# A change to a kernel

A Trainium2 kernel in Tile. Each change is traced through the code before it is run; then its result is given, and at the end why.

## The inputs

From the reference program:

~~~python
kernel_name = 'mk_conv_preact_d2_conv_nchw32_f4a4f8'
def setup_inputs(seed: int = 0):
    np.random.seed(seed)
    _w = jnp.asarray
    def _rec_inputs():
        import jax
        import jax.numpy as jnp
        _gk = jax.random.key(seed)
        x = 0.007807 + 0.1251 * jax.random.normal(jax.random.fold_in(_gk, 1), (32, 32, 128, 128), jnp.float32)
        return x
    x = _rec_inputs()
    def _L0_conv_setup():
        import jax, jax.numpy as jnp
        import numpy as np
        NUM_ITER = 5
        B_S, C, N_C = (32, 32, 128)
        key = jax.random.key(seed)
        X = jax.random.normal(key, (B_S, C, N_C, N_C), dtype=jnp.float32)
        A = jnp.einsum('bcij,bckj->bcik', X, X) / N_C
        A = A + 0.001 * jnp.eye(N_C, dtype=jnp.float32)
        return {'A': A}
    _L0_conv_all = _L0_conv_setup()
    _L0_conv_in = {k: v for k, v in _L0_conv_all.items() if k in ()}
    del _L0_conv_all
    def _L1_conv_setup():
        import jax, jax.numpy as jnp
        import numpy as np
        M1 = 32
        M2 = 32
        key = jax.random.key(seed)
        k1, k2, k3 = jax.random.split(key, 3)
        in_ch, out_ch = (32, 32)
        scale = 1.0 / (in_ch * out_ch)
        x = jax.random.normal(k1, (8, in_ch, 256, 256), dtype=jnp.float32)
        weights1 = scale * jax.random.uniform(k2, (in_ch, out_ch, M1, M2), dtype=jnp.float32)
        weights2 = scale * jax.random.uniform(k3, (in_ch, out_ch, M1, M2), dtype=jnp.float32)
        return {'x': x, 'weights1': weights1, 'weights2': weights2}
    _L1_conv_all = _L1_conv_setup()
    _L1_conv_in = {k: v for k, v in _L1_conv_all.items() if k in ('weights1', 'weights2', )}
    del _L1_conv_all
    return {
        "x": x,
        "L1_conv_weights1": _L1_conv_in["weights1"],
        "L1_conv_weights2": _L1_conv_in["weights2"],
    }
~~~

## The kernel

This version passes the check below.

~~~python
from contextlib import ExitStack
import concourse.bass as bass
import concourse.tile as tile
from concourse import mybir
from concourse.masks import make_identity
from concourse._compat import with_exitstack
F32 = mybir.dt.float32
AF = mybir.ActivationFunctionType
ALU = mybir.AluOpType
AX = mybir.AxisListType
PSUM = bass.MemoryType.PSUM
DRAM = bass.MemoryType.DRAM
P = 128
B = 32
C = 32
G = 16
LANES, LESS = 9, 5
FAR, NEAR = 27 / 9, 25 / 5
GROUPS = (20, 7, 3, 2)
QA = 3 + 12 ** (1 / 3)
QR = 2 * QA - 9
QD = 39 / QA
MS = 1 / QR
EYE = QD * MS * MS
QF = EYE / (36 / 16)
EYE_V = 3 * MS
EYE_Q = 36 / 39 * MS
QS = 16 / 39 * MS
TURNED = QS / MS
FIRST = GROUPS[0] - 1
MORE = FIRST * 8 + 6
NB = 8
EPS = 1e-5
K = 64
KK = 16
L = 32
T_FW = slice(0, 64)
T_FH = slice(64, 192)
T_IH = slice(192, 320)
T_IW = slice(320, 576)
T_COLS = 576
class InOrder:
    def __init__(self, tc):
        self.tensor, self.vector, self.scalar, self.gpsimd, self.sync = (
            Engine(tc, getattr(tc.nc, n)) for n in ("tensor", "vector", "scalar", "gpsimd", "sync")
        )
class Engine:
    def __init__(self, tc, engine):
        self.tc, self.engine = tc, engine
    def __getattr__(self, name):
        issue = getattr(self.engine, name)
        def issued(*args, **kw):
            return self.tc.keep_in_program_order(issue(*args, **kw))
        return issued
@with_exitstack
def conv_preact_kernel(
    ctx: ExitStack,
    tc: tile.TileContext,
    x: bass.AP,
    xt_in: bass.AP,
    xs_in: bass.AP,
    wk: bass.AP,
    table: bass.AP,
    out: bass.AP,
):
    nc = InOrder(tc)
    const = ctx.enter_context(tc.tile_pool(name="const", bufs=1))
    dram = ctx.enter_context(tc.tile_pool(name="dram", bufs=1, space=DRAM))
    tab = const.tile([P, T_COLS], F32, name="tab")
    nc.sync.dma_start(out=tab, in_=table)
    ident = const.tile([P, P], F32, name="ident")
    make_identity(tc.nc, ident)
    eye1 = const.tile([P, 1, P], F32, name="eye")
    nc.vector.tensor_scalar_mul(eye1[:, 0, :], ident, EYE)
    eye = eye1.to_broadcast([P, 4, P])
    eyes = []
    for n, f in (("v", EYE_V), ("q", EYE_Q), ("p", EYE_V * TURNED)):
        e = const.tile([P, 1, P], F32, name=f"eye_{n}")
        nc.vector.tensor_scalar_mul(e[:, 0, :], ident, f)
        eyes.append(e.to_broadcast([P, 4, P]))
    eye_v, eye_q, eye_p = eyes
    avg_mean = const.tile([P, P], F32, name="avg_mean")
    nc.vector.memset(avg_mean, -1.0 / 512)
    avg_v = const.tile([P, 1], F32, name="avg_v")
    nc.vector.memset(avg_v, 0.5 / (P * P))
    avg_0 = const.tile([P, 1], F32, name="avg_0")
    nc.vector.memset(avg_0, -P * P / 256)
    mid = [dram.tile([P, C, P], F32, name=f"mid{b}", tag=f"mid{b}") for b in range(B)]
    xs, od = [], []
    for i, n in enumerate(GROUPS):
        few = n <= NB
        shape = [KK // 2, P, n, 64] if few else [KK, P, B, 32]
        if i == len(GROUPS) - 1:
            od.append(dram.tile([4, KK, 16 * n, 64], F32, name=f"od{i}", tag=f"od{i}"))
            continue
        xs.append(dram.tile(shape, F32, name=f"xs{i}", tag=f"xs{i}"))
        shape = [KK, 4, 32, 8 * C] if few else [KK, 4, B, L * C]
        od.append(dram.tile(shape, F32, name=f"od{i}", tag=f"od{i}"))
    where = [(i, b) for i, n in enumerate(GROUPS) for b in range(n)]
    stp = ctx.enter_context(tc.tile_pool(name="stp", bufs=4))
    up = ctx.enter_context(tc.tile_pool(name="up", bufs=1))
    sp = ctx.enter_context(tc.tile_pool(name="sp", bufs=1))
    small = ctx.enter_context(tc.tile_pool(name="small", bufs=1))
    sets = ctx.enter_context(tc.tile_pool(name="sets", bufs=1))
    ps8 = ctx.enter_context(tc.tile_pool(name="ps8", bufs=8, space=PSUM))
    first = ExitStack()
    early = first.enter_context(tc.tile_pool(name="early", bufs=1, side="right"))
    modes = inv = None
    diags, plain = [], []
    def change():
        nonlocal modes, inv, early
        first.close()
        early = None
        modes = ctx.enter_context(tc.tile_pool(name="modes", bufs=1, side="right"))
        inv = ctx.enter_context(tc.tile_pool(name="inv", bufs=1, side="right"))
        for i in range(2):
            diags.append(modes.tile([P, 2048], F32, name=f"diag{i}"))
            plain.append(modes.tile([P, 1024], F32, name=f"plain{i}"))
    tail = False
    def page(name):
        return modes.tile([P, 1024], F32, tag="page", name=name, bufs=3)
    def bank():
        return ps8.tile([P, 4, P], F32, tag="ps", name="ps")
    def warm(n):
        ps = bank()
        for _ in range(n):
            nc.tensor.matmul(ps, ident, tab[:, 0:512], start=True, stop=True)
    def root(v, n, s):
        s0 = small.tile([P, n], F32, tag="root_0", name="root_0")
        nc.scalar.activation(s0, v, AF.Sqrt)
        yield
        q = small.tile([P, n], F32, tag="root_1", name="root_1")
        nc.vector.reciprocal(q, s0)
        nc.vector.tensor_mul(q, q, v)
        nc.vector.tensor_tensor(q, q, s0, ALU.add)
        nc.vector.tensor_scalar_mul(s, q, 0.5)
    def moments(st, ms, tag):
        n = st.shape[1]
        f = st.rearrange("p g (e t) -> p g e t", t=3)
        nc.vector.tensor_reduce(ms, f[:, :, :, 1], AX.X, ALU.add)
        yield from pause
        pm = bank()[:, 0, 0:n]
        nc.tensor.matmul(pm, avg_mean, ms, start=True, stop=True)
        nm = small.tile([P, n], F32, tag=f"{tag}_nm", name=f"{tag}_nm", bufs=2)
        nc.vector.tensor_scalar_mul(nm, pm, 2.0)
        d = small.tile([P, n, 2], F32, tag=f"{tag}_d", name=f"{tag}_d")
        nc.vector.tensor_tensor(
            d, f[:, :, :, 1], nm[:, :, None].to_broadcast([P, n, 2]), ALU.add
        )
        nc.vector.tensor_mul(d, d, d)
        nc.vector.scalar_tensor_tensor(d, d, 128.0, f[:, :, :, 2], ALU.mult, ALU.add)
        return nm, d
    pause = (None, None)
    def kept(issued):
        return issued
    def prep(bs, made):
        n = len(bs)
        nc_, ng = n * C, n * G
        first_b = bs[0]
        st = small.tile([P, ng, 6], F32, tag="a_st", name=f"a_st{first_b}", bufs=2)
        tiles = []
        parts = [(b, i) for b in bs for i in range(C // 4)]
        ahead = 3 if first_b else 8
        def load(k):
            b, i = parts[k]
            if first_b or i < 4:
                t = stp.tile([P, 2, 2 * P], F32, tag="xs", name=f"xs{b}_{i}")
            else:
                t = four("turn", True).rearrange("p (j c) x -> p j (c x)", j=2)
            src = xs_in[b, :, 2 * i : 2 * i + 2].rearrange("p g h c -> p g (h c)")
            kept(nc.scalar.dma_start(out=t, in_=src))
            tiles.append(t)
        for k in range(ahead):
            load(k)
        yield
        for k in range(len(parts)):
            for j in range(2):
                nc.vector.bn_stats(st[:, 2 * k + j, :], tiles[k][:, j, :])
            yield
            if k + ahead < len(parts):
                load(k + ahead)
        ms = small.tile([P, ng], F32, tag="a_ms", name=f"a_ms{first_b}")
        nm, d = yield from moments(st, ms, "a")
        yield from pause
        pq = bank()[:, 0, 0:nc_]
        nc.tensor.matmul(pq, avg_mean, d.rearrange("p g c -> p (g c)"), start=True, stop=True)
        if not first_b:
            warm(5)
        v = small.tile([P, nc_ + ng], F32, tag="a_v", name=f"a_v{first_b}")
        nc.vector.tensor_scalar_mul(v[:, 0:nc_], pq, -512 / (P * P))
        yield
        vg = small.tile([P, ng], F32, tag="a_vg", name=f"a_vg{first_b}")
        nc.vector.tensor_reduce(
            vg, v[:, 0:nc_].rearrange("p (g c) -> p g c", c=2), AX.X, ALU.add
        )
        nc.vector.tensor_scalar(v[:, nc_:], vg, 0.5, EPS, ALU.mult, ALU.add)
        yield
        s = small.tile([P, nc_ + ng], F32, tag="a_r_s", name=f"a_r_s{first_b}", bufs=2)
        yield from root(v, nc_ + ng, s)
        iv = small.tile([P, nc_ + ng], F32, tag="a_inv", name=f"a_inv{first_b}")
        nc.vector.reciprocal(iv, s)
        yield
        sc = small.tile([P, nc_], F32, tag="a_sc", name=f"a_sc{first_b}", bufs=2)
        nc.vector.tensor_scalar_mul(sc, iv[:, 0:nc_], MS / P)
        off = small.tile([P, ng, 2], F32, tag="a_off", name=f"a_off{first_b}", bufs=2)
        nc.vector.tensor_tensor(
            off,
            sc.rearrange("p (g c) -> p g c", c=2),
            nm[:, :, None].to_broadcast([P, ng, 2]),
            ALU.mult,
        )
        off = off.rearrange("p g c -> p (g c)")
        sn = small.tile([P, nc_], F32, tag="a_t_s", name=f"a_t_s{first_b}", bufs=3)
        for k, b in enumerate(bs):
            g, c = slice(k * G, k * G + G), slice(k * C, k * C + C)
            made[b] = (nm[:, g], sc[:, c], off[:, c], sn[:, c])
        yield
        nn = small.tile([P, ng, 2], F32, tag="a_d", name=f"a_n{first_b}")
        nc.vector.tensor_tensor(
            nn,
            s[:, 0:nc_].rearrange("p (g c) -> p g c", c=2),
            iv[:, nc_:, None].to_broadcast([P, ng, 2]),
            ALU.mult,
        )
        nn = nn.rearrange("p g c -> p (g c)")
        for far in sorted({is_far(b) for b in bs}):
            of = [k for k, b in enumerate(bs) if is_far(b) == far]
            c = slice(of[0] * C, of[-1] * C + C)
            f = EYE_Q * QS if far else EYE * QF
            nc.vector.tensor_scalar_mul(nn[:, c], nn[:, c], P * (1.5 / f) ** 2)
        yield
        yield from root(nn, nc_, sn)
        yield
    rooms = dict(b=(4, 6), xt=(10, 5), x=(3, 2), r=(4, 0), v=(3, 2), w=(3, 2), q=(4, 2))
    rooms.update(my=(4, 3), mb=(2, 4), t=(3, 2), y4=(2, 2), turn=(0, 4))
    turns = dict.fromkeys(rooms, 0)
    def four(tag, more):
        n, m = rooms[tag]
        shape = [P, 4, 2, P] if tag == "my" else [P, 4, P]
        if more:
            turns[tag] += 1
            if turns[tag] % (n + m) >= n:
                return early.tile(shape, F32, tag=tag + "_early", name=tag, bufs=m)
        return sets.tile(shape, F32, tag=tag, name=tag, bufs=n)
    def taken(ps, tag, more, f=1.0):
        t = four(tag, more)
        if f == 1.0:
            nc.scalar.copy(t, ps)
        else:
            nc.scalar.mul(t, ps, f)
        return t
    def plus(ps, f, t, tag, more):
        s = four(tag, more)
        nc.vector.scalar_tensor_tensor(s, ps, f, t, ALU.mult, ALU.add)
        return s
    def blocks(t):
        return t.rearrange("p c x -> p (c x)").rearrange("p (a c j) -> p a c j", a=4, c=4)
    def minus(eye, m, t):
        nc.gpsimd.tensor_tensor(t, eye, m, ALU.subtract)
        return t
    def products(lhsT, rhs):
        ps = bank()
        for j in range(4):
            nc.tensor.matmul(ps[:, j, :], lhsT[:, j], rhs[:, j], start=True, stop=True)
        return ps
    def transposed(t):
        ps = bank()
        for j in range(4):
            nc.tensor.transpose(ps[:, j, :], t[:, j, :], ident)
        return ps
    def is_far(b):
        return 0 < b < FIRST
    def has_more(b, g):
        return b * (C // 4) + g < MORE
    raw = {}
    def fetch(b, g):
        queue = nc.sync if is_far(b) else nc.scalar
        xt, t = four("xt", has_more(b, g)), four("b", has_more(b, g))
        kept(queue.dma_start(out=t, in_=x[b, :, 4 * g : 4 * g + 4, :]))
        kept(queue.dma_start(out=xt, in_=xt_in[b, :, 4 * g : 4 * g + 4, :]))
        raw[b, g] = xt, t
    norms = []
    def staged(b, g, nm, sc, off, sn):
        m = four("x", has_more(b, g))
        xt, mb = raw.pop((b, g))
        def on_scalar(t, x, offset, scale, c):
            c = slice(c, c + 1)
            kept(
                nc.scalar.activation(t, x, AF.Identity, bias=offset[:, c], scale=scale[:, c])
            )
        for j in range(4):
            c = 4 * g + j
            if j < 2 or not is_far(b):
                kept(
                    nc.gpsimd.tensor_scalar(
                        m[:, j, :],
                        xt[:, j, :],
                        nm[:, c // 2 : c // 2 + 1],
                        sc[:, c : c + 1],
                        ALU.add,
                        ALU.mult,
                    )
                )
            else:
                on_scalar(m[:, j, :], xt[:, j, :], off, sc, c)
            on_scalar(mb[:, j, :], mb[:, j, :], off, sc, c)
            yield
        v = minus(eye_v, mb, four("v", True)) if is_far(b) else None
        ready.append((xt, m, mb, v))
        yield
    def near_quartic(m, mb, more):
        v = plus(m, -QA * MS, products(mb, m), "v", more)
        yield
        r = four("r", more)
        nc.gpsimd.tensor_tensor(r, mb, eye, ALU.add)
        yield
        w = plus(transposed(v), 1.0, r, "w", more)
        yield from rest
        q = plus(products(v, w), QF / (16 * MS**4), eye, "q", more)
        yield from rest
        return q
    def turned(ps, more):
        t = four("turn", more)
        nc.vector.transpose(blocks(t), ps.rearrange("p c (i b) -> p b c i", b=4))
        return t
    def away(t):
        held = dram.tile([P, 512], F32, name="turn", tag="turn", bufs=12)
        kept(nc.sync.dma_start(out=held, in_=t.rearrange("p c x -> p (c x)")))
        return held
    def back(held, tag, more):
        t = four(tag, more)
        src = held.rearrange("(a i) (b x) -> (i b) a x", a=4, b=4)
        into = t.rearrange("p c x -> p (c x)").rearrange("p (a x) -> p a x", a=4)
        kept(nc.sync.dma_start(out=into, in_=src))
        return t
    def by_rows(t):
        return blocks(t).rearrange("p a c j -> p c a j")
    def far_quartic(m, mb, v, f, later, more):
        ps = products(m, mb)
        held = away(turned(ps, more))
        if later:
            yield
        nc.vector.scalar_tensor_tensor(v, ps, 1 / (9 * MS), v, ALU.mult, ALU.add)
        if not later:
            yield
        minus(eye_q, m, m)
        yield
        w = back(held, "w", more)
        yield
        yield from rest
        q = plus(products(v, by_rows(w)), 9 / (39 * MS**2 * f**2), m, "q", more)
        yield from rest
        return q
    rest = (None, None)
    def newton(g, sn, xt, m, mb, v, far, more):
        qf, et, eye_t = (QS, EYE_Q, eye_q) if far else (QF, EYE, eye)
        if far:
            q = yield from far_quartic(m, mb, v, 1.0, False, more)
        else:
            q = yield from near_quartic(m, mb, more)
        my = four("my", more)
        y = my[:, :, 0, :]
        nc.scalar.mul(y, products(q, mb if far else m), 1 / (MS * qf))
        yield from rest
        m = my[:, :, 1, :]
        ps = products(y, q) if far else products(q, y)
        if far:
            held = away(turned(ps, more))
            yield
            nc.scalar.mul(m, ps, MS / qf)
            yield
            mb = back(held, "mb", more)
            yield from rest
            yield from rest
            v = four("r", more)
            form = "p c (a j) -> p c a j"
            minus(eye_p.rearrange(form, a=4), by_rows(mb), v.rearrange(form, a=4))
            q = yield from far_quartic(m, by_rows(mb), v, TURNED, True, more)
            w, y4 = four("t", more), four("y4", more)
            nc.scalar.mul(w, products(q, by_rows(mb)), 1 / (MS * qf * TURNED))
            ps = products(q, y)
            for j in range(4):
                c = 4 * g + j
                nc.scalar.mul(y4[:, j, :], ps[:, j, :], sn[:, c : c + 1])
        else:
            nc.scalar.mul(m, ps, MS / qf)
            yield from rest
            mb = taken(transposed(m), "mb", more)
            yield from rest
            q = yield from near_quartic(m, mb, more)
            both = [bank().rearrange("p (j k) x -> p j k x", k=2) for _ in range(2)]
            for j in range(4):
                nc.tensor.matmul(both[j // 2][:, j % 2], q[:, j], my[:, j], start=True, stop=True)
            w, y4 = four("t", more), four("y4", more)
            for h in range(2):
                nc.scalar.mul(w[:, 2 * h : 2 * h + 2, :], both[h][:, :, 1, :], 1 / (MS * qf))
            for j in range(4):
                c = 4 * g + j
                nc.scalar.mul(y4[:, j, :], both[j // 2][:, j % 2, 0, :], sn[:, c : c + 1])
        yield from rest
        t = plus(products(w, q), -0.5 * et / (1.5 * qf), eye_t, "t", more)
        yield from rest
        ps = products(y4, t) if far else products(t, y4)
        nc.vector.tensor_tensor(xt, ps, xt, ALU.add)
        if not todo and lanes.count(None) == LANES - 1:
            warm(2)
        yield
    folds = {}
    settled = []
    def settle(b, g, st, xt):
        kept(nc.sync.dma_start(out=mid[b][:, 4 * g : 4 * g + 4, :], in_=xt))
        if g % 2 == 0:
            folds[b, g // 2] = sets.tile([P, 8, P], F32, tag="fold", name=f"fold{b}_{g}", bufs=3)
        f = folds[b, g // 2][:, 4 * (g % 2) : 4 * (g % 2) + 4, :]
        for half, op in enumerate((ALU.add, ALU.subtract)):
            nc.gpsimd.tensor_tensor(
                f[:, :, 64 * half : 64 * half + 64], xt[:, :, 0:64], xt[:, :, 64:128], op
            )
        for j in range(2):
            at = 8 * (g // 2 % 2) + 4 * (g // 4) + 2 * (g % 2) + j
            nc.vector.bn_stats(
                st[:, at, :], xt[:, 2 * j : 2 * j + 2, :].rearrange("p c h -> p (c h)")
            )
        settled.append(rounds)
        yield
    def forward(b, q, u):
        yield
        fs = [folds.pop((b, 2 * q + i)) for i in range(2)]
        ps = bank()
        out = ps.rearrange("p j x -> p (j x)").rearrange("p (c h) -> p c h", h=64)
        cos, sin = (slice(T_FW.start + 32 * i, T_FW.start + 32 * i + 32) for i in range(2))
        for i in (1, 0):
            rows = slice(64 * i + 32, 64 * i + 64)
            kept(
                nc.tensor.matmul(
                    out[rows, :, 1:64], tab[:, sin], fs[i][:, :, 65:128], start=True, stop=True
                )
            )
            rows = slice(64 * i, 64 * i + 32)
            kept(
                nc.tensor.matmul(out[rows], tab[:, cos], fs[i][:, :, 0:64], start=True, stop=True)
            )
        for i in (1, 0):
            rows = slice(64 * i + 32, 64 * i + 64)
            kept(
                nc.tensor.matmul(
                    out[rows, :, 0], tab[:, cos], fs[i][:, :, 64], start=True, stop=True
                )
            )
        nc.vector.transpose(
            u[:, q].rearrange("p c a l -> p (c a l)"), ps.rearrange("p j x -> p (j x)")
        )
        yield
    scales = {}
    def summed(b, st):
        mq = small.tile([P, 2, G], F32, tag="b_mq", name=f"b_mq{b}")
        _, d = yield from moments(st, mq[:, 0, :], "b")
        yield
        nc.vector.tensor_reduce(mq[:, 1, :], d, AX.X, ALU.add)
        wide = small.tile([P, 2, G, 2], F32, tag="b_wide", name=f"b_wide{b}")
        nc.vector.tensor_copy(wide, mq[:, :, :, None].to_broadcast([P, 2, G, 2]))
        wide = wide.rearrange("p k g c -> p k (g c)")
        yield from pause
        pv = bank()[:, 0, :]
        for i in range(4):
            rows = slice(C * i, C * i + C)
            nc.tensor.matmul(pv[rows, 0:1], wide[:, 1, :], avg_v, start=True, stop=True)
        nc.tensor.matmul(pv[0:C, 1:2], wide[:, 0, :], avg_0, start=True, stop=True)
        v = small.tile([P, 2], F32, tag="b_v", name=f"b_v{b}")
        nc.vector.tensor_scalar(v[:, 0:1], pv[:, 0:1], 1.0, EPS, ALU.mult, ALU.add)
        nc.vector.tensor_copy(v[0:C, 1:2], pv[0:C, 1:2])
        yield
        s = small.tile([P, 3], F32, tag="b_r", name=f"b_r{b}")
        nc.scalar.activation(s[:, 0:1], v[:, 0:1], AF.Sqrt)
        yield
        nc.vector.reciprocal(s[:, 1:2], s[:, 0:1])
        nc.vector.tensor_scalar(
            s[:, 2:3], v[:, 0:1], s[:, 1:2], s[:, 1:2], ALU.mult, ALU.mult
        )
        nc.vector.tensor_scalar(s[:, 2:3], s[:, 2:3], -0.5, 1.5, ALU.mult, ALU.add)
        r = small.tile([P, 1], F32, tag="b_inv", name=f"b_inv{b}")
        nc.vector.tensor_mul(r, s[:, 1:2], s[:, 2:3])
        scales[b] = v, r
        yield
    def spectrum(b, u):
        uv = u.rearrange("p q c a (t e l) -> p a e t (q c) l", e=2, l=4)
        ps = [bank() for _ in range(2)]
        for a in range(2):
            for i in range(2):
                for e in range(2):
                    rows = slice(64 * i, 64 * i + 64)
                    nc.tensor.matmul(
                        ps[i][64 * e : 64 * e + 64, 0:2, :],
                        tab[rows, T_FH.start + a * K : T_FH.start + (a + 1) * K],
                        uv[rows, a, e],
                        start=(a == 0),
                        stop=(a == 1),
                    )
        z = sp.tile([P, 4, P], F32, tag="sp", name="z", bufs=2)
        for i in range(2):
            nc.scalar.copy(
                z.rearrange("p t (l i c) -> p t l i c", i=2, c=G)[:, :, :, i, :],
                ps[i].rearrange("p a x -> p (a x)")[:, 0:256].rearrange(
                    "p (t c l) -> p t l c", c=G, l=4
                ),
            )
        yield
        v, r = scales.pop(b)
        ps = transposed(z)
        spec = sp.tile([P, 4, P], F32, tag="sp", name=f"spec{b}", bufs=2)
        spec = spec.rearrange("p a x -> p (a x)").rearrange("p (k q t) -> p k q t", q=4, t=8)
        nc.scalar.activation(
            spec.rearrange("p k q t -> p t (k q)"),
            ps.rearrange("p t (e k) -> p (t e) k", e=2),
            AF.Identity,
            scale=r,
        )
        yield
        nc.vector.scalar_tensor_tensor(
            spec[0:C, 0, 0, 0:1], v[0:C, 1:2], r[0:C], spec[0:C, 0, 0, 0:1], ALU.mult, ALU.add
        )
        yield
        i, j = where[b]
        if i == len(xs):
            for e, t in enumerate(diags):
                for l4 in range(4):
                    rows = slice(32 * l4, 32 * l4 + 32)
                    copy = nc.scalar.copy if l4 % 2 else nc.vector.tensor_copy
                    copy(
                        t.rearrange("p (m b l f) -> p m b l f", b=2, l=4, f=4)[rows, :, j, l4, :],
                        spec[rows, 8 * e : 8 * e + 8].rearrange("p k q (h f) -> p (k q h) f", f=4),
                    )
            if tail:
                warm(2)
            yield
            return
        kept(
            nc.sync.dma_start(
                out=xs[i][:, :, j, :].rearrange("k p m -> p k m"),
                in_=spec.rearrange("p (k e) q t -> p k (e q t)", e=KK // xs[i].shape[0]),
            )
        )
        yield
    def wide_products(i):
        n = GROUPS[i]
        wts = [t.rearrange("p (l q t o) -> p l q t o", l=4, q=4, t=4) for t in diags]
        xks = [t.rearrange("p (b m) -> p b m", b=B) for t in plain]
        def load(step):
            kk, h = divmod(step, 2)
            for l4 in range(4):
                rows = slice(32 * l4, 32 * l4 + 32)
                kept(nc.sync.dma_start(out=wts[h][rows, l4], in_=wk[kk, rows, h]))
            if not h:
                kept(nc.sync.dma_start(out=xks[kk % 2][:, 0:n, :], in_=xs[i][kk, :, 0:n, :]))
        def store(kk, om):
            kept(
                nc.sync.dma_start(
                    out=od[i][kk].rearrange("q b x -> (q b) x"),
                    in_=om,
                )
            )
        for t in diags + plain:
            nc.gpsimd.memset(t, 0.0)
        load(0)
        load(1)
        done = None
        for step in range(2 * KK):
            yield
            kk, h = divmod(step, 2)
            wt, xk = wts[h], xks[kk % 2]
            if not h:
                om = page(f"om{i}_{kk}")
            pm = bank()
            for t in range(4):
                for q in range(4):
                    nc.tensor.matmul(
                        pm[32 * q : 32 * q + 32, t, :],
                        xk[:, :, 8 * q + 4 * h + t],
                        wt[:, :, q, t, :],
                        start=True,
                        stop=True,
                    )
            nc.scalar.copy(
                om.rearrange("p (o l) -> p o l", l=L)[:, :, 16 * h : 16 * h + 16],
                pm.rearrange("p t (l o) -> p o (t l)", l=4),
            )
            if done and not h:
                store(*done)
            if h:
                done = kk, om
            if step + 2 < 2 * KK:
                load(step + 2)
        store(*done)
        yield
    def small_products(i):
        n = GROUPS[i]
        parts = [slice(32 * q, 32 * q + 4 * n) for q in range(4)] if n < NB else [slice(0, P)]
        size = 4 * n * 64
        xks = [
            t[:, size * j : size * j + size].rearrange("p (b m) -> p b m", m=64)
            for t in diags
            for j in range(2048 // size)
        ]
        wts = [t.rearrange("p (e q t o) -> p e q t o", e=2, q=4, t=4) for t in plain]
        def load_weights(kk):
            kept(nc.sync.dma_start(out=wts[kk % len(wts)], in_=wk[kk]))
        def load_spectra(k2):
            for l4 in range(4):
                rows = slice(32 * l4, 32 * l4 + 32)
                kept(
                    nc.sync.dma_start(
                        out=xks[k2 % len(xks)][rows, n * l4 : n * l4 + n, :],
                        in_=xs[i][k2, rows, 0:n, :],
                    )
                )
        def store(k2, om):
            for rows in parts:
                kept(
                    nc.sync.dma_start(
                        out=od[i][2 * k2 : 2 * k2 + 2].rearrange("e q b x -> (q b) e x")[rows],
                        in_=om.rearrange("p (e x) -> p e x", e=2)[rows],
                    )
                )
        for t in diags:
            nc.gpsimd.memset(t, 0.0)
        for kk in range(2):
            load_weights(kk)
        for k2 in range(len(xks)):
            load_spectra(k2)
        done = None
        for kk in range(KK):
            yield
            if kk % 2:
                yield
            k2, e = divmod(kk, 2)
            wt, xk = wts[kk % len(wts)], xks[k2 % len(xks)]
            if not e:
                pm = bank()
            for t in range(8):
                for q in range(4):
                    nc.tensor.matmul(
                        pm[32 * q : 32 * q + 4 * n, 2 * e + t // 4, 32 * (t % 4) : 32 * (t % 4) + 32],
                        xk[:, :, 32 * e + 8 * q + t],
                        wt[:, t // 4, q, t % 4, :],
                        start=True,
                        stop=True,
                    )
            if kk + len(wts) < KK:
                load_weights(kk + len(wts))
            if done and not e:
                store(*done)
            if e:
                om = page(f"om{i}_{k2}")[:, 0:512]
                for j, rows in enumerate(parts):
                    copy = nc.vector.tensor_copy if j % 2 else nc.scalar.copy
                    copy(om[rows], pm.rearrange("p a x -> p (a x)")[rows])
                done = k2, om
                if k2 + len(xks) < KK // 2:
                    load_spectra(k2 + len(xks))
        store(*done)
        if i == len(GROUPS) - 2:
            for t in diags:
                nc.gpsimd.memset(t, 0.0)
            for kk in range(2):
                load_weights(kk)
        yield
    def last_products(i):
        for e in range(2):
            load_input(B - GROUPS[i], e)
        for kk in range(KK):
            if kk % 4 == 0:
                yield
                om = page(f"om{i}_{kk}").rearrange("p (f s o) -> p s f o", f=4, s=8)
            if kk % 2 == 0:
                pm = bank()
            for h in range(2):
                if kk < 2:
                    wt = plain[kk][:, 512 * h : 512 * h + 512].rearrange("p (q x) -> p q x", q=4)
                else:
                    wt = late_wts[2 * kk - 4 + h]
                for q in range(4):
                    m = 8 * (kk % 8) + 2 * q + h
                    nc.tensor.matmul(
                        pm[32 * q : 32 * q + 32, 2 * (kk % 2) + h, :],
                        diags[kk // 8][:, 32 * m : 32 * m + 32],
                        wt[:, q, :],
                        start=True,
                        stop=True,
                    )
            if kk % 2:
                half = kk % 4 // 2
                copy = nc.vector.tensor_copy if half else nc.scalar.copy
                copy(
                    om[:, 4 * half : 4 * half + 4], pm.rearrange("p s (f o) -> p s f o", f=4)
                )
            if kk % 4 == 3:
                for f in range(4):
                    queue = nc.scalar if f % 2 else nc.sync
                    kept(
                        queue.dma_start(
                            out=od[i][f, kk - 3 : kk + 1].rearrange("k r x -> r k x"),
                            in_=om[f::4, :, f, :].rearrange("p (k h) o -> p k (h o)", h=2),
                        )
                    )
        warm(9)
        yield
    def weights():
        kinds = [("b", 2)] * 3 + [("x", 2), ("b", 4), ("x", 4), ("x", 10)]
        kinds += [("my", 11)] * 2 + [("r", 12)] * 3 + [("mb", 15)] * 2 + [("v", 15)] * 2
        kinds += [("w", 16)] * 2 + [("my", 16), ("r", 17), ("v", 18)] + [("q", 19)] * 3
        first = B * C // 4 - 10
        spare = []
        for half in range(4, 2 * KK):
            while not spare:
                if kinds and kinds[0][1] <= len(steps_of_last):
                    t = four(kinds.pop(0)[0], False)
                elif len(settled) > first and settled[first] < rounds - 4:
                    t = four("xt", False)
                    first += 1
                else:
                    yield
                    continue
                spare.extend([t] if len(t.shape) == 3 else [t[:, :, k, :] for k in range(2)])
            t = spare.pop(0)
            late_wts.append(t)
            kept(
                nc.sync.dma_start(
                    out=t, in_=wk[half // 2, :, half % 2].rearrange("p q t o -> p q (t o)")
                )
            )
            yield
    obs = {}
    yts = {}
    def load_products(b):
        if b < B and b not in obs:
            g, n = where[b]
            few = GROUPS[g] <= NB
            ob = page(f"or{b}") if few else inv.tile([P, 1024], F32, tag="ob", name=f"ob{b}", bufs=2)
            if g == len(GROUPS) - 1:
                pass
            elif few:
                src, dst = od[g][:, :, n : 4 * GROUPS[g] : GROUPS[g], :].rearrange("k q l x -> (k q) l x"), "p (l x) -> p l x"
            else:
                src, dst = od[g][:, :, n, :].rearrange("k q x -> (k q) x"), "p (l x) -> p (l x)"
            if g == len(GROUPS) - 1:
                src = od[g].rearrange("f k (q b l) x -> b f k q (l x)", q=4, l=4)[n]
                src, dst = src.rearrange("f k q x -> (k q) f x"), "p (l x) -> p l x"
            for e in range(2):
                kept(nc.sync.dma_start(out=ob[64 * e : 64 * e + 64].rearrange(dst, l=4), in_=src))
            obs[b] = ob
    def load_input(b, e):
        if b >= B or (b, e) in yts:
            return
        yts[b, e] = []
        for i in range(2):
            o = 16 * e + 8 * i
            turn = len(yts) + i
            if len(settled) == B * C // 4 and not folds and turn % 3 == 2:
                y = sets.tile([P, 8, P], F32, tag="fold", name=f"yt{b}_{o}", bufs=3)
            else:
                y = inv.tile([P, 8, P], F32, tag="yt", name=f"yt{b}_{o}", bufs=6)
            kept(nc.sync.dma_start(out=y, in_=mid[b][:, o : o + 8, :]))
            yts[b, e].append(y)
    stores = []
    def store():
        while stores:
            b, o, y = stores.pop(0)
            kept((nc.scalar if tail else nc.sync).dma_start(out=out[b, :, o : o + 8, :], in_=y))
    sums = []
    holding = []
    def unfold():
        while sums:
            b, o, y, d = sums.pop(0)
            engine = nc.vector if tail and o % 16 else nc.gpsimd
            for half, op in enumerate((ALU.subtract, ALU.add)):
                yh = y[:, :, 64 * half : 64 * half + 64]
                engine.tensor_tensor(yh, yh, d, op)
            stores.append((b, o, y))
    placed = {}
    def place(b):
        if GROUPS[where[b][0]] > NB:
            placed[b] = obs[b]
            return
        ob = placed[b] = inv.tile([P, 1024], F32, tag="ob", name=f"ob{b}", bufs=2)
        if where[b][0] == len(GROUPS) - 1:
            for h, copy in enumerate((nc.scalar.copy, nc.vector.tensor_copy)):
                copy(
                    ob.rearrange("p (o h f l) -> p h o f l", h=2, f=4, l=4)[:, h],
                    obs[b].rearrange("p (f l h o) -> p h o f l", f=4, l=4, h=2)[:, h],
                )
        else:
            nc.scalar.copy(
                ob.rearrange("p (o t l) -> p o t l", t=8, l=4),
                obs[b].rearrange("p (l t o) -> p o t l", l=4, t=8),
            )
    def inverse(b):
        more = where[b][1] < GROUPS[where[b][0]] - 1
        if b not in placed:
            load_products(b)
            if tail and more:
                load_products(b + 1)
            load_input(b, 0)
            yield
            place(b)
            if not tail:
                yield
        ob = placed.pop(b).rearrange("p (e j m) -> p e j m", e=2, j=4)
        if more:
            load_products(b + 1)
        pg = [bank() for _ in range(2)]
        for j in range(4):
            for e in range(2):
                rows = slice(64 * e, 64 * e + 64)
                nc.tensor.matmul(
                    pg[e][:, j, :], ob[rows, e, j, :], tab[rows, T_IH], start=True, stop=True
                )
        gts = []
        for e in range(2):
            gts.append(inv.tile([P, 4, P], F32, tag="gt", name=f"gt{b}_{e}", bufs=3))
            nc.scalar.copy(gts[e], pg[e])
        if tail and more:
            place(b + 1)
        store()
        load_input(b, 1)
        unfold()
        yield
        for e in range(2):
            store()
            py = [bank().rearrange("p j x -> p (j x)") for _ in range(4)]
            py = [p.rearrange("p (c x) -> p c x", c=4) for p in py]
            cos, sin = (slice(T_IW.start + P * i, T_IW.start + P * i + P) for i in range(2))
            for table, h in ((cos, slice(0, 65)), (sin, slice(65, 128))):
                for i in range(4):
                    rows = slice(32 * i, 32 * i + 32)
                    nc.tensor.matmul(
                        py[i][:, :, h],
                        tab[rows, table],
                        gts[e][rows, :, h],
                        start=True,
                        stop=True,
                    )
            d = page(f"d{b}_{e}").rearrange("p (c h) -> p c h", h=64)
            for i in range(2):
                for j in range(2):
                    n = 2 * (1 - i) + j
                    nc.scalar.copy(d[:, 4 * n : 4 * n + 4, :], py[n][:, :, 64:128])
                for j in range(2):
                    y = yts[b, e][i][:, 4 * j : 4 * j + 4, :]
                    y = y.rearrange("p c (s h) -> p c s h", s=2)
                    half = py[2 * i + j][:, :, None, 0:64].to_broadcast([P, 4, 2, 64])
                    nc.vector.tensor_tensor(y, half, y, ALU.add)
                unfold()
                sums.append((b, 16 * e + 8 * i, yts[b, e][i], d[:, 8 * i : 8 * i + 8, :]))
                if not i:
                    holding.append(b)
                    yield
                    holding.pop()
                    store()
            if e and more:
                load_input(b + 1, 0)
                if b + 1 not in placed:
                    place(b + 1)
            yield
        if not more:
            unfold()
            yield
            store()
    made = {}
    preps = []
    posts = []
    specs = []
    prods = []
    backs = []
    def step(queue):
        while queue and next(queue[0], queue) is queue:
            queue.pop(0)
    late_wts = []
    steps_of_last = []
    loads = []
    rounds = 0
    lanes = [None] * LANES
    due = 0
    todo = [(b, g) for b in range(B) for g in range(C // 4)]
    fetches = list(todo)
    stages = list(todo)
    ready = []
    ended = {}
    def stage():
        b, g = stages.pop(0)
        if g == 0:
            while b not in made:
                step(preps)
        while coming and (b, g) >= coming[0][0]:
            preps.append(prep(coming.pop(0)[1], made))
        norms.append(staged(b, g, *made[b]))
        if fetches:
            fetch(*fetches.pop(0))
    def end(b, g, xt):
        if g == 0:
            u = up.tile([P, 2, 8, 2, L], F32, tag="u", name=f"u{b}")
            st = small.tile([P, G, 6], F32, tag="b_st", name=f"b_st{b}", bufs=2)
            ended[b] = (u, st)
        u, st = ended[b]
        posts.append(settle(b, g, st, xt))
        if g == C // 4 - 1:
            posts.append(then(summed(b, st)))
        if g % 4 == 3:
            posts.append(forward(b, g // 4, u))
        if g == C // 4 - 1:
            posts.append(last(b, u))
    def then(following):
        specs.append(following)
        return
        yield
    def last(b, u):
        specs.append(spectrum(b, u))
        i, n = where[b]
        if n == GROUPS[i] - 1:
            specs.append(follow(i))
        return
        yield
    def follow(i):
        if i == len(GROUPS) - 1:
            prods.append(last_products(i))
        else:
            prods.append((small_products if GROUPS[i] <= NB else wide_products)(i))
        backs.append(finish(prods))
        for b in range(B):
            if where[b][0] == i:
                backs.append(inverse(b))
        yield
    def finish(queue):
        while queue:
            yield
    preps.append(prep([0], made))
    step(preps)
    coming = [((0, 0), [1])] + [((b - 2, 4 if b < FIRST else 2), [b, b + 1]) for b in range(2, B, 2)]
    fetch(*fetches.pop(0))
    stage()
    fetch(*fetches.pop(0))
    while todo or any(lanes) or posts or specs or prods or backs:
        tail = not todo and not any(lanes)
        if early and len(settled) >= MORE:
            change()
        for i in range(LANES):
            step(norms)
            step(loads)
            far = todo and is_far(todo[0][0])
            under_way = [is_far(lane[0]) for lane in lanes if lane]
            room = far or under_way.count(False) + 0.6 * under_way.count(True) < LESS
            if lanes[i] is None and todo and room and rounds >= due:
                due = max(due, rounds - 1) + (FAR if far else NEAR)
                while norms:
                    step(norms)
                b, g = todo.pop(0)
                xt = ready[0][0]
                lanes[i] = (b, g, xt, newton(g, made[b][3], *ready.pop(0), far, has_more(b, g)))
                if stages:
                    stage()
                if not todo:
                    loads.append(weights())
            if lanes[i] is not None:
                b, g, xt, steps = lanes[i]
                if (b, g) == (B - 1, C // 4 - 1):
                    steps_of_last.append(rounds)
                if next(steps, lanes) is lanes:
                    lanes[i] = None
                    end(b, g, xt)
            if i == 1 and (early or rounds % 2):
                step(preps)
            if i == 2 or tail:
                step(specs)
            if i == 3 or tail:
                step(posts)
            turn = rounds % 10 in (0, 3, 7)
            if i == 0 and not turn or tail:
                step(prods)
            if i == 0 and (turn or holding) or tail and not (posts or specs):
                step(backs)
        rounds += 1
def _order():
    import numpy as np
    return np.concatenate([np.arange(65), np.arange(127, 64, -1)])
def _table():
    import numpy as np
    k = np.concatenate([np.arange(32), np.arange(96, 128)]).reshape(4, KK).T.reshape(K)
    n = _order()
    row = 2 * np.pi * (np.outer(n, k) % P) / P
    col = 2 * np.pi * (np.outer(n, np.arange(L)) % P) / P
    t = np.zeros((P, T_COLS))
    t[:, T_FW] = np.concatenate([np.cos(col), np.sin(col)], 1)
    half = np.concatenate([np.cos(row), -np.sin(row)], 1)[0:64]
    half[0] = np.concatenate([k % 2 == 0, k % 2 == 1])
    half = half.reshape(2, 32, 2, K).transpose(2, 1, 0, 3).reshape(64, P)
    t[:, T_FH] = np.tile(half, (2, 1))
    half = np.concatenate([np.cos(row)[0:64], np.sin(row)[0:64]])
    half[0], half[64] = k % 2 == 0, -(k % 2)
    t[:, T_IH] = np.tile(half.T, (2, 1))
    t[:, T_IW] = np.tile(np.concatenate([np.cos(col).T, np.sin(col).T], 1) / (P * P), (4, 1))
    return t.astype(np.float32)
_OUT = (B, P, C, P)
def kernel(**inputs):
    import numpy as np
    import concourse.bacc as bacc
    from concourse.bass_utils import run_bass_kernel_spmd
    nc = bacc.Bacc("TRN2", target_bir_lowering=False, num_devices=1)
    order = _order()
    x = np.asarray(inputs["x"])[:, :, order][..., order]
    w = np.stack([np.asarray(inputs[f"L1_conv_weights{i}"]) for i in (1, 2)])
    w = w.reshape(2, 2, 2, 8, 2, 4, 4, 2, KK, 2, 4, 4)
    w = w.transpose(8, 11, 2, 1, 3, 9, 0, 7, 10, 4, 6, 5)
    arrays = {
        "in_x": np.ascontiguousarray(x.transpose(0, 2, 1, 3)),
        "in_xs": np.ascontiguousarray(
            x.transpose(0, 3, 1, 2).reshape(B, P, G, 2, P).transpose(0, 1, 2, 4, 3)
        ),
        "in_xt": np.ascontiguousarray(x.transpose(0, 3, 1, 2)),
        "in_wk": np.ascontiguousarray(w).reshape(KK, P, 2, 4, 4, C),
        "in_table": _table(),
    }
    aps = {
        n: nc.dram_tensor(n, a.shape, mybir.dt.from_np(a.dtype), kind="ExternalInput").ap()
        for n, a in arrays.items()
    }
    args = [aps[f"in_{n}"] for n in ("x", "xt", "xs", "wk", "table")]
    args.append(nc.dram_tensor("out", _OUT, F32, kind="ExternalOutput").ap())
    with tile.TileContext(nc) as tc:
        conv_preact_kernel(tc, *args)
    r = run_bass_kernel_spmd(nc, [arrays], core_ids=[0])
    out = np.empty((B, C, P, P), np.float32)
    out[:, :, order[:, None], order[None, :]] = r.results[0]["out"].transpose(0, 2, 3, 1)
    return out
~~~

## The check

Each version is built for the chip and then run in the instruction-level simulator with its race detector on. The run must end, and the outputs must be finite and agree with the reference within bounds. A version can fail by a data race, a semaphore race, a deadlock, NaN or inf, wrong values, a read of memory that it has not written, or a refusal by the build. The simulator fills memory that was never written with NaN and refuses most reads of bytes that still belong to an earlier tile. Tile gives a tile its slot at its first write; tiles of one tag take their slots in the order in which the code first writes them, while other ready work may be reordered; a deadlock over slots is found when the kernel is built.

## Change 1, to the kernel above

~~~diff
--- before.py
+++ after.py
@@ -667,6 +667,8 @@
     def last_products(i):
         for e in range(2):
             load_input(B - GROUPS[i], e)
+        negative.append(four("y4", False).rearrange("p c x -> p (c x)"))
+        nc.scalar.mul(negative[0][:, 0:256], tab[:, T_IW], -1.0)
         for kk in range(KK):
             if kk % 4 == 0:
                 yield
@@ -768,6 +770,7 @@
             kept((nc.scalar if tail else nc.sync).dma_start(out=out[b, :, o : o + 8, :], in_=y))
     sums = []
     holding = []
+    negative = []
     def unfold():
         while sums:
             b, o, y, d = sums.pop(0)
@@ -822,8 +825,41 @@
             place(b + 1)
         store()
         load_input(b, 1)
+        if negative and more:
+            load_input(b + 1, 0)
+            load_input(b + 1, 1)
         unfold()
         yield
+        if where[b][0] == len(GROUPS) - 1:
+            for e in range(2):
+                py = [bank().rearrange("p c (s h) -> p c s h", s=2) for _ in range(4)]
+                minus_t, plus_t = negative[0][:, 0:256], tab[:, T_IW]
+                parts = [(minus_t, P, 0, 65, 63), (plus_t, P, 1, 65, 63)]
+                parts += [(minus_t, 0, 0, 64, 1), (plus_t, 0, 1, 64, 1)]
+                quads = [slice(32 * i, 32 * i + 32) for i in range(4)]
+                for i, rows in enumerate(quads):
+                    both = gts[e][rows, :, None, 0:64].to_broadcast([32, 4, 2, 64])
+                    nc.tensor.matmul(py[i], plus_t[rows, 0:P], both, start=True, stop=False)
+                for t, at, s, h, n in parts:
+                    for i, rows in enumerate(quads):
+                        nc.tensor.matmul(
+                            py[i][:, :, s, h % 64 : h % 64 + n],
+                            t[rows, at : at + P],
+                            gts[e][rows, :, h : h + n],
+                            start=False,
+                            stop=(h == 64 and s == 1),
+                        )
+                for i in range(4):
+                    y = yts[b, e][i // 2][:, 4 * (i % 2) : 4 * (i % 2) + 4, :]
+                    whole = py[i].rearrange("p c s h -> p c (s h)")
+                    nc.vector.tensor_tensor(y, whole, y, ALU.add)
+                    if i % 2:
+                        o = 16 * e + 4 * (i - 1)
+                        kept(nc.sync.dma_start(out=out[b, :, o : o + 8, :], in_=yts[b, e][i // 2]))
+                if not e:
+                    yield
+            yield
+            return
         for e in range(2):
             store()
             py = [bank().rearrange("p j x -> p (j x)") for _ in range(4)]
@@ -975,7 +1011,10 @@
             turn = rounds % 10 in (0, 3, 7)
             if i == 0 and not turn or tail:
                 step(prods)
-            if i == 0 and (turn or holding) or tail and not (posts or specs):
+            end_of_last = len(steps_of_last) >= 16 and not tail
+            if i == 0 and (turn or holding) and not end_of_last:
+                step(backs)
+            if tail and not posts:
                 step(backs)
         rounds += 1
 def _order():
~~~

### Trace

**Step 1, the hunks in order.**
- `last_products` takes a tile of tag `y4` (pool `sets`, 2 slots) and fills columns 0:256 with `-tab[:, T_IW]`.
- `negative = []` is a new closure list.
- `inverse` loads both halves of image `b + 1` early when `negative and more` (tag `yt`, 6 slots; `fold`, 3 slots).
- `inverse` gains a path for the last group: four banks per `e`, PSUM accumulation in place of `d`, DVE add, direct store on `nc.sync`, early `return`.
- The round loop stops `step(backs)` while `end_of_last`, and in the tail requires only empty `posts`.

**Step 2, the `y4` tile.** Could it wait for a slot for ever, or be overwritten later? `four("y4", False)` returns `sets.tile(..., bufs=2)`. The only other users are the `newton` lanes. `last_products` is queued by `follow(3)`, which follows `spectrum(31)`, so every lane has issued its last read of `y4`. `kinds` in `weights` names b, x, my, r, mb, v, w, q, and separately `xt`; never `y4`. The slot is obtainable and nothing takes it afterwards. Width is 512 per partition, and 256 are written. Readers use `minus_t[rows, at : at + P]` with `at` 0 or 128, all written. `inverse(30)` runs only after `finish(prods)` sees `prods` empty, so `negative[0]` exists.

**Step 3, algebra of the new path.** The old path: `py[h]` is cos·g[h] for h 0..64 and sin·g[h] for 65..127; `half` adds `py[0:64]` to both halves of y; `unfold` subtracts d in half 0 and adds it in half 1, with d = `py[64:128]`. So d[0] = cos·g[64], and d[k] = sin·g[64+k] for k 1..63.

The new path: `both` gives cos·g[0:64] for s = 0, 1. `(minus_t, P, 0, 65, 63)` writes s = 0, columns 65 % 64 = 1 up to 64, with −sin·g[65:128]. `(plus_t, P, 1, 65, 63)` does the same for s = 1 with plus. The two one-column parts put ∓cos·g[64] at column 0. Signs and columns agree.

Channels: the old tile i, part j used `py[2 * i + j]`; the new uses `yts[b, e][i // 2]`, part `i % 2`. The store is at i = 1 with o = 16e, and at i = 3 with o = 16e + 8. The old o was 16e + 8i over i = 0, 1. Same.

**Step 4, PSUM accumulation.** Does a group lose bits? Each `py[i]` is a full bank of 4·2·64 = 512 fp32. The first matmul has `start=True` over all 512 columns and 128 partitions, so every bit is set, and each `start=False` matmul adds. The Trainium skill's PSUM page says a start clears a whole bank × quadrants. Here each bank has only one start, and four separate banks are used. Row tile i writes only bank i, so the warning about two row tiles in one bank is met. `stop` is true on the last part only (h = 64, s = 1), and the DVE add reads after it. Bank reuse by e = 1 waits for the DVE readers that Tile tracks.

**Step 5, operand legality.** lhsT is [32, 128] and rhs [32, 4, 2, 64] with step 0 in one dim, both starting at partition 32i. Output is [128, 4, 2, 64]; partials are [128, 4, 63] and [128, 4, 1]. Three free dims fit the 4-D layout. The DVE add takes one PSUM input and one SBUF input and writes SBUF. The scalar multiply is SBUF to SBUF.

**Step 6, slots for the early loads.** Image 31 is loaded before image 30's stores are issued, and both use `nc.sync` in order. If 31 needed a slot held by 30, the queue would block on itself. Count with `turn = len(yts) + i`: 60 entries exist before image 30.
- (30,0): 61 → yt, 62 → fold.
- (30,1): 62 → fold, 63 → yt.
- (31,0): 63 → yt, 64 → yt.
- (31,1): 64 → yt, 65 → fold.

Total yt is 5 of 6 and fold 3 of 3. `folds` is empty and `settled` is 256 there, because spectrum 31 follows both. Anything left from image 29 has its stores issued before `inverse(30)` starts, since `inverse(29)` ends with `unfold`, `yield`, `store`. No slot of image 30 is needed, so the queue does not block on itself.

**Step 7, the scheduling gate.** `newton` for a near image has about 23 yields, so `end_of_last` holds for the last seven or so rounds of lane (31, 7). With launches 5 rounds apart, group 2's inverses (27..29) are probably under way then. What is stopped may be at the `holding` yield, where four `py` banks are still unread: after i = 0, `py[0]` and `py[1]` still await the d copy, `py[2]` and `py[3]` the add. Before, the next round resumed it.

Do the lanes starve? `ps8` has 8 slots and slots come from a free pool, so four remain. In that window `small_products(2)` has ended (group 2's inverses wait for `prods` empty). Lanes and `specs` write a bank and issue its reader before yielding; the most taken at once is two (`both`, `spectrum`). Four suffice. The first tail round resumes it by `holding` at i = 0. Slower, not stuck.

**Step 8, tail order.** Backs may now step while `specs` is not empty, so the rest of group 2 runs alongside `spectrum(31)`. Those touch `z`, `spec`, `diags` and their banks; the inverse touches `ob`, `gt`, `yt`, page and `tab`. Nothing is shared but banks, consumed promptly. At i = 0 in a turn round backs may step twice, which is only more progress. Group 3's `finish` is queued together with `last_products`, so it cannot pass early. Remaining group 2 work overlaps `last_products` less than before, as it may start sooner. `weights` depends on `steps_of_last` and `settled`, neither of which changes, so `late_wts` is as full as before.

**Step 9, what the early return drops.** Dropped are `sums`, the final `unfold` and `store`, `load_input(b + 1, 0)` and `place(b + 1)`. The new path appends nothing to `sums`; image 29 drained its own. In the tail `place(31)` was already done after the gt copies, and both loads of 31 were issued. For b = 31, `load_input(31, 1)` returns at once. All sixteen-channel halves are stored directly.

**Step 10, weighing.** No step leaves a fault. The riskiest access is the early load of image 31 ahead of image 30's stores on one queue; `turn % 3 == 2` spreads the eight tiles as 5 and 3, closing it. Second are the banks held over the gate, closed by free-pool slots and the four remaining banks. The remaining doubt is the builder's handling of partial accumulation and of the zero-step moving operand. The forecast is a pass.

Verdict before the run: it passes the check (chance of passing: 85 in 100).

### Result

The version passed the check. It also gave the right result on a Trainium2 chip.

## Why change 1 passed

A near version deadlocked:

~~~text
DeadlockException: Deadlock detected!
Tile yt30_16_37045 (needed by I-37046, InstDMACopy from kernel.py::53) is waiting for a slot of tag 'yt' of pool 'inv' (bufs=6); all of that tag's slots are held by yt27_24_36612, yt28_0_36791, yt28_16_36877, yt28_24_36879, yt28_8_36793, yt30_8_37043.
Tile om3_8_37133 (needed by I-37169, InstTensorCopy from kernel.py::53) is waiting for a slot of tag 'page' of pool 'modes' (bufs=3); all of that tag's slots are held by om3_0_37051, om3_4_37092, or29_36859.
[cut]
~~~

From that version to this one:

~~~diff
--- before.py
+++ after.py
@@ -835,16 +835,18 @@
                 py = [bank().rearrange("p c (s h) -> p c s h", s=2) for _ in range(4)]
                 minus_t, plus_t = negative[0][:, 0:256], tab[:, T_IW]
-                parts = [(t, 0, s, 0, 64) for s, t in ((0, plus_t), (1, plus_t))]
-                parts += [(t, P, s, 65, 63) for s, t in ((0, minus_t), (1, plus_t))]
-                parts += [(t, 0, s, 64, 1) for s, t in ((0, minus_t), (1, plus_t))]
+                parts = [(minus_t, P, 0, 65, 63), (plus_t, P, 1, 65, 63)]
+                parts += [(minus_t, 0, 0, 64, 1), (plus_t, 0, 1, 64, 1)]
+                quads = [slice(32 * i, 32 * i + 32) for i in range(4)]
+                for i, rows in enumerate(quads):
+                    both = gts[e][rows, :, None, 0:64].to_broadcast([32, 4, 2, 64])
+                    nc.tensor.matmul(py[i], plus_t[rows, 0:P], both, start=True, stop=False)
                 for t, at, s, h, n in parts:
-                    for i in range(4):
-                        rows = slice(32 * i, 32 * i + 32)
+                    for i, rows in enumerate(quads):
                         nc.tensor.matmul(
                             py[i][:, :, s, h % 64 : h % 64 + n],
                             t[rows, at : at + P],
                             gts[e][rows, :, h : h + n],
-                            start=(h == 0),
-                            stop=(h > 0),
+                            start=False,
+                            stop=(h == 64 and s == 1),
                         )
                 for i in range(4):
@@ -1013,5 +1015,5 @@
             if i == 0 and (turn or holding) and not end_of_last:
                 step(backs)
-            if tail and not (posts or specs or prods):
+            if tail and not posts:
                 step(backs)
         rounds += 1
~~~

The place that could most easily break is the hand-over from group 2's inverses to `last_products`. The gate `end_of_last` leaves some of those inverses unfinished when the tail begins. `last_products` then opens with `load_input(B - GROUPS[i], e)` and goes on to claim `page` tiles.

`if tail and not posts:` keeps this right. Backs step while `specs` still holds work and then alternate with `prods`, so group 2's stores and `place(29)` are issued early. They are likely nearly drained before `last_products` starts.

In the near version's tail, backs had to wait for `prods` to empty, apart from a step at `i == 0` of a turn or `holding` round. Its message shows the result: `yt30_16` waits on slots held by `yt27_24`, four `yt28` tiles and `yt30_8`, and `om3_8` waits on `or29` and two earlier `om3` tiles. The stores that free the `yt27` and `yt28` tiles, and the `place(29)` that frees `or29`, would be written only after `last_products` has asked for both waiting tiles. That order is read from the code and the message.

The near version carried a second fault, not run: `start=(h == 0)` is true for both s in one bank. By the skill's PSUM page the second start clears the first half's bits, so later matmuls would overwrite those sums. The passing version has one start over the whole bank.

The trace in hindsight. The forecast was right, but the trace only partly closed the main risk. Step 4 correctly closed the PSUM half: one start per bank. Step 8 reached the deciding condition, yet compared tiles only with `spectrum(31)`; of `last_products`, which shares `yt`, `fold` and `page`, it said only that the overlap shrinks. Its "Nothing is shared but banks" also misses `tab`, which both only read, and its list for the inverse leaves out `fold`. Step 7 checked only the banks that a stopped inverse holds, not its `yt` and `page` slots.

Step 6 rests on a guess: "60 entries exist before image 30". `last_products`, not `inverse(30)`, makes the first load of image 30. In the near run no `yt29` had been loaded: 58 entries make image 30's first turns 59 (fold) and 60 (`yt30_8`), as its message shows. Step 10 therefore ranks the wrong access first.

The pass settles the doubts about partial accumulation and the zero-step operand, in simulator and on the chip.

To carry over. When a change delays one generator queue, check which pool slots its unfinished work holds, and whether the queue now running first claims the same tags before the releasing reads and stores are written.
